# A change to a kernel

A Trainium2 kernel in raw Bass. Each change is traced through the code before it is run; then its result is given, and at the end why.

## The inputs

From the reference program:

~~~python
kernel_name = 'mk_lm_tower_d1_tok_ids768_r4_e3adf7'
~~~

The reference program's inputs, by name, type and shape:

~~~text
x: int32 [32, 128]
itok_BS_0_4999: int32 [32, 128]
mask_BS_i0_1: int32 [32, 128]
pos_BS: int32 [32, 128]
L0_tok_word_table: float32 [30522, 192]
L0_tok_domain_table: float32 [1250, 128]
L0_tok_pos_table: float32 [128, 192]
L0_tok_type_table: float32 [2, 192]
L0_tok_proj_w: float32 [192, 128]
L0_tok_proj_b: float32 [192]
L0_tok_ln_gamma: float32 [192]
L0_tok_ln_beta: float32 [192]
L0_attn_Wqr: float32 [192, 192]
L0_attn_Wqi: float32 [192, 192]
L0_attn_Wkr: float32 [192, 192]
L0_attn_Wki: float32 [192, 192]
L0_attn_Wv: float32 [192, 192]
L0_ffn_ln1_w: float32 [192]
L0_ffn_ln1_b: float32 [192]
L0_ffn_ln2_w: float32 [192]
L0_ffn_ln2_b: float32 [192]
L0_ffn_attn_qkv_w: float32 [192, 576]
L0_ffn_attn_qkv_b: float32 [576]
L0_ffn_attn_proj_w: float32 [192, 192]
L0_ffn_attn_proj_b: float32 [192]
L0_ffn_w_g: float32 [192, 8]
L0_ffn_exp_fc_w: float32 [8, 192, 768]
L0_ffn_exp_fc_b: float32 [8, 1, 768]
L0_ffn_exp_proj_w: float32 [8, 768, 192]
L0_ffn_exp_proj_b: float32 [8, 1, 192]
~~~

## The kernel

This version passes the check below. Parts that the changes do not touch are left out, as marked.

~~~python
from contextlib import ExitStack
import concourse.bass as bass
from concourse import mybir
F32 = mybir.dt.float32
F32R = mybir.dt.float32r
BF16 = mybir.dt.bfloat16
I32 = mybir.dt.int32
U32 = mybir.dt.uint32
ALU = mybir.AluOpType
ACT = mybir.ActivationFunctionType
AX = mybir.AxisListType
SEQS, SEQ, HID = 32, 128, 192
REST = HID - 128
TOKENS = SEQS * SEQ
HEADS, HEAD_DIM = 12, 16
GROUP = 4
GROUPS = SEQS // GROUP
BLOCKS = 3
JOBS = GROUP * BLOCKS
EXPERTS, TOPK, FF = 8, 2, 768
FF_CHUNKS = FF // 128
CAP = (TOPK * 5 * TOKENS) // (4 * EXPERTS)
CAP += CAP % 2
SLOTS = EXPERTS * CAP
CAP_TILES = CAP // 128
CHUNKS = [(0, 4), (4, 4), (8, 2)]
# ... lines 27 to 30 left out
def back_turns(slot):
    fills = [("probT", slot)] if slot < JOBS else []
# ... lines 33 to 35 left out
def back_fills_causal(slot):
    fills = back_turns(slot)
    for s in range(GROUP):
        fills += [("ctxT", s)] if slot == 3 * s + 5 else []
        fills += [("out", s)] if slot == 3 * s + 6 else []
        fills += [("zT", s)] if slot == 3 * s + 9 else []
    fills += [("logits", 0)] if slot == 19 else []
# ... lines 43 to 49 stand in the diff
    return projections(slot, 6) + ([("value", slot - 14)] if 14 <= slot <= 17 else [])
def prep_fills_embedding(slot):
    fills = [("domT", 0), ("domT", 1)] if slot == 12 else []
    fills += [("embed", 0), ("embed", 1)] if slot == 13 else []
    return fills + prep_fills(slot)
def prep_fills(slot):
    return [("xT", slot - 21)] if 21 <= slot <= 22 else []
class Phase:
    def __init__(self, sem, name, front, back, prep, values_per_fill):
        self.front, self.back, self.prep, self.values_per_fill = front, back, prep, values_per_fill
# ... lines 60 to 72 left out
    def named(self, what):
        if what not in self.step:
            self.step[what] = self.sem(f"{self.name}_{what}")
        return self.step[what]
class Turn:
    def __init__(self, first, front=None, back=None, prep=None, loops=1):
        self.front, self.back, self.prep, self.first = front, back, prep, first
        self.by_slot = [[(role, f) for role, some in (("front", front), ("back", back), ("prep", prep)) if some
                         for f in {"front": some[0].front, "back": some[0].back,
# ... lines 82 to 90 left out
    def groups(self, g):
        return [some and (some[0], g + some[1]) for some in (self.front, self.back, self.prep)]
    def schedule(self, g):
        shift = {"front": 0, "back": 1, "prep": -1}
        roles = {"front": self.front, "back": self.back, "prep": self.prep}
# ... lines 96 to 101 left out
def tower_kernel(nc, ids, kinds, word_table, domain_table, pos_table, kind_rows, domain_w, mag_qk, mag_v,
                 causal_qk, causal_qk_b, causal_v, ln_cols, rows, out_w, gate_w, fc_w, fc_b, pj_w, pj_b, out):
    ctx = ExitStack()
    with ctx:
# ... lines 106 to 116 left out
        resid = sb("resid", [128, SEQS, HID])
        xin = sb("xin", [128, SEQS, HID])
# ... lines 119 to 123 left out
        ln_c = sb("ln_c", [128, 8])
# ... lines 125 to 131 left out
        x_hi = sb("x_hi", [128, 2, GROUP * 128], F32R)
        x_lo = sb("x_lo", [128, GROUP * 128], F32R)
# ... lines 134 to 160 left out
        stats = sb("stats", [128, GROUP, 6])
        moments = sb("moments", [128, GROUP, 2])
# ... lines 163 to 171 left out
        out_b = work[:, 2304:2304 + HID]
        x_full = sb("x_full", [128, 2, 256])
# ... lines 174 to 197 left out
        slots_now = sb("slots_now", [128, 2, 2, CAP_TILES], I32)
# ... lines 199 to 204 left out
        mag = Phase(sem, "mag", front_fills_magnitude, back_turns, prep_fills_embedding, 2)
        cau = Phase(sem, "cau", front_fills_causal, back_fills_causal, prep_fills, 1)
        ring_full = [sem(f"ring_full{i}") for i in range(RING)]
        ring_free = [sem(f"ring_free{i}") for i in range(RING)]
        last = GROUPS - 1
        lead = Turn(0, prep=(mag, 1))
        mag_first = Turn(lead.end, front=(mag, 0), prep=(mag, 1))
        mag_loop = Turn(mag_first.end, front=(mag, 0), back=(mag, -1), prep=(mag, 1), loops=GROUPS - 2)
        mag_last = Turn(mag_loop.end, front=(mag, 0), back=(mag, -1), prep=(cau, -last))
        bridge = Turn(mag_last.end, front=(cau, 0), back=(mag, last), prep=(cau, 1))
        cau_loop = Turn(bridge.end, front=(cau, 0), back=(cau, -1), prep=(cau, 1), loops=GROUPS - 2)
        cau_last = Turn(cau_loop.end, front=(cau, 0), back=(cau, -1))
        tail = Turn(cau_last.end, back=(cau, -1))
# ... lines 218 to 235 left out
        z_kept = sem("z_kept")
# ... lines 237 to 247 left out
        slot_x = [square[:, i, :, :, :].rearrange("p h m k -> p h (m k)") for i in range(2)] + [xn[:, 0:2, :]]
        hidden = raw.rearrange("p (u f t) -> p u f t", u=2, f=FF_CHUNKS)
        OUT_RING = 5
        slot_y = z_t[:, :, :].rearrange("p c t -> p (c t)")[:, 0:OUT_RING * HID].rearrange(
            "p (t d) -> p t d", t=OUT_RING)
# ... lines 253 to 258 stand in the diff
        gap_ready = sem("gap_ready")
        gap_exp = sem("gap_exp")
        hots_made = sem("hots_made")
        hots_used = sem("hots_used")
        mapped = sem("mapped")
        map_ready = sem("map_ready")
# ... lines 265 to 276 left out
        ex_turn_full = [sem(f"ex_turn_full{i}") for i in range(2)]
        ex_turn_free = [sem(f"ex_turn_free{i}") for i in range(2)]
        ex_whole = sem("ex_whole")
        ex_high = sem("ex_high")
# ... lines 281 to 293 left out
        def apart(eng):
            eng.sem_inc(wait_ended, 1)
        @blk.sync
        def _(sp):
# ... lines 298 to 304 left out
            load(ln_c[:, :], ln_cols)
# ... lines 306 to 312 left out
            for w_src, v_src, done, after in ((mag_qk, mag_v, mag_w_loaded, None),
# ... lines 314 to 316 left out
                if after is not None:
# ... lines 318 to 324 left out
                if after is None:
# ... lines 326 to 334 left out
            with sp.Fori(0, GROUPS, 1) as g:
                sp.wait_ge(z_kept, GROUP * g + GROUP + 2)
                rows_ = token_in[bass.ds(GROUP * 128 * g, GROUP * 128), :].rearrange("(t p) d -> p t d", p=128)
                tiles = xin[:, bass.ds(GROUP * g, GROUP), :]
                sp.dma_start(rows_[:, :, 0:HID], tiles).then_inc(rows_stored, 16)
                sp.dma_start(rows_[:, :, HID:256], tiles[:, :, 128:HID]).then_inc(rows_stored, 16)
            sp.wait_ge(cau.pv_done, JOBS * GROUPS + 2)
# ... lines 342 to 353 left out
            for i in range(OUT_RING):
                sp.wait_ge(y_stored[i], 16 * EXPERTS * CAP_TILES // OUT_RING)
# ... lines 356 to 364 left out
        def _(pool):
            gp = nc.gpsimd
            gp.memset(zeros[:, :], 0.0).then_inc(const_made, 1)
            gp.memset(half[:, :], -0.5)
            gp.memset(kind_hot[:, :], 1.0)
            gp.memset(ident[:, :], 0.0)
            gp.memset(causal[:, :], 0.0)
            gp.iota(kind_sc[:, 0:1], pattern=[[0, 1]], base=-1, channel_multiplier=2,
                    allow_small_or_imprecise_dtypes=True)
            gp.iota(kind_sc[:, 1:2], pattern=[[0, 1]], base=1, channel_multiplier=-1,
                    allow_small_or_imprecise_dtypes=True)
            gp.memset(below[:, :], 1.0)
            gp.memset(ones_b[:, :], 1.0)
            gp.memset(one_f[:, :], 1.0)
            gp.memset(vals[:, :, :, :], 0.0).then_inc(const_made, 1)
            pool.wait_ge(const_made, 2)
            gp.affine_select(out=ident[:, :], in_=ident[:, :], compare_op=ALU.not_equal, fill=1.0, base=0,
                             pattern=[[-1, 128]], channel_multiplier=1)
            gp.affine_select(out=below[:, :], in_=below[:, :], compare_op=ALU.is_gt, fill=0.0, base=0,
                             pattern=[[1, 128]], channel_multiplier=-1)
            gp.affine_select(out=causal[:, :], in_=causal[:, :], compare_op=ALU.is_ge, fill=MASKED, base=0,
                             pattern=[[-1, 128]], channel_multiplier=1)
            gp.memset(vals[:, :, :, HEAD_DIM:HEAD_DIM + 1], 1.0).then_inc(ident_ready, 1)
            pool.wait_ge(const_loaded, CONST)
            def power(n, src, dst, eps, p, name, base):
                k = p.named(name + "_eps")
                gp.tensor_scalar(dst, src, eps, None, ALU.add).then_inc(k, 1)
                pool.wait_ge(k, n + 1)
                gp.tensor_tensor(dst, dst, half[:, 0:dst.shape[1]], ALU.pow).then_inc(p.named(name), 1)
            def gathers(g):
                pool.wait_ge(mag.named("emb_affine0"), g + 1)
                gp.tensor_copy(id_now[:, :, :], id_all[:, :, bass.ds(GROUP * g, GROUP)]).then_inc(id_copied, 1)
                pool.wait_ge(id_copied, g + 1)
                apart(pool)
                for table, dst, done, i in ((domain_table, got_dom, dom_got, 1), (word_table, got_word, word_got, 0),
                                            (pos_table, got_pos, pos_got, 2)):
                    for s in range(GROUP):
                        gp.indirect_dma_start(dst[:, s, :], None, table[:, :],
                                              bass.IndirectOffsetOnAxis(id_now[:, i, s:s + 1], 0)
                                              ).then_inc(done, 16)
            def embedding_norms(g):
                pool.wait_ge(mag.named("emb_moments"), g + 1)
                apart(pool)
                power(g, moments[:, :, 1], rstd[:, 0, :], WORD_EPS, mag, "emb_rstd", 0)
                pool.wait_ge(mag.named("x_moments"), g + 1)
                apart(pool)
                power(g, moments[:, :, 1], rstd[:, 1, :], LN_EPS, mag, "x_rstd", 0)
            def negate_max_roots(g):
                for s in range(GROUP):
                    pool.wait_ge(mag.named("max_root_done"), GROUP * g + s + 1)
                    apart(pool)
                    gp.tensor_scalar(neg_max[:, s, :], row_root[:, s, :], -1.0, None,
                                     ALU.mult).then_inc(mag.neg_max_done, 1)
            def take_row(u, t):
                c, (t0, nt) = next((c, at) for c, at in enumerate(CHUNKS) if at[0] <= t < sum(at))
                gp.indirect_dma_start(slot_x[c][:, t - t0, :], None, token_in[:, :],
                                      bass.IndirectOffsetOnAxis(slots_now[:, u, 0, t:t + 1], 0)
                                      ).then_inc(x_loaded[c], 16)
            def put_row(e, u, t):
                pool.wait_ge(y_free[t % 2], e * (CAP_TILES // 2) + t // 2 + 2)
                apart(pool)
                gp.indirect_dma_start(token_out[:, :], bass.IndirectOffsetOnAxis(slots_now[:, u, 1, t:t + 1], 0),
                                      slot_y[:, t % OUT_RING, :], None, bounds_check=TOPK * TOKENS - 1,
                                      oob_is_err=False).then_inc(y_stored[t % OUT_RING], 16)
            def slots_at_hand(a, table, e, u, done):
                gp.tensor_copy(slots_now[:, u, a, :], table[:, bass.ds(e * CAP_TILES, CAP_TILES)]).then_inc(done, 1)
# ... lines 431 to 441 stand in the diff
                        slots_at_hand(0, slot_src, e + 1, 1 - u, src_copied)
                    slots_at_hand(1, slot_dst, e, u, dst_copied)
                    for t in range(CAP_TILES):
                        for c, (t0, nt) in enumerate(CHUNKS):
                            if more and t == t0:
                                pool.wait_ge(x_turned[c], e + 2)
                                apart(pool)
# ... lines 449 to 456 left out
            def layer_norm_scales(g):
                n = g
                pool.wait_ge(cau.named("moments"), n + 1)
                apart(pool)
                power(n, moments[:, :, 1], rstd[:, 0, :], LN_EPS, cau, "first_rstd", 0)
                k = cau.named("second_var")
                pool.wait_ge(cau.named("first_rstd"), n + 1)
                gp.tensor_tensor(rstd[:, 2, :], moments[:, :, 1], rstd[:, 0, :], ALU.mult).then_inc(k, 1)
                pool.wait_ge(k, 2 * n + 1)
                gp.tensor_tensor(rstd[:, 3, :], rstd[:, 2, :], rstd[:, 0, :], ALU.mult).then_inc(k, 1)
                pool.wait_ge(k, 2 * n + 2)
                apart(pool)
                power(n, rstd[:, 3, :], rstd[:, 1, :], LN_EPS, cau, "second_rstd", 0)
            def negate_max(g):
                for s in range(GROUP):
                    pool.wait_ge(cau.scores_free, 2 * (JOBS * g + 3 * s + 3) + 2)
                    apart(pool)
                    gp.tensor_scalar(neg_max[:, s, :], row_max[:, s, :], -0.25, None,
                                     ALU.mult).then_inc(cau.neg_max_done, 1)
            def z_scale(g, s):
                n = GROUP * g + s
                pool.wait_ge(cau.named("z_moments"), n + 1)
                apart(pool)
# ... lines 480 to 486 stand in the diff
                if back and back[0] is cau:
                    for s in range(GROUP):
                        z_scale(back[1], s)
                        keep_z(back[1], s)
                if prep and prep[0] is mag:
                    gathers(prep[1])
                    embedding_norms(prep[1])
                elif prep:
                    layer_norm_scales(prep[1])
                if front:
                    (negate_max_roots if front[0] is mag else negate_max)(front[1])
# ... lines 498 to 507 left out
            gp.iota(number, pattern=[[1, 128]], base=0, channel_multiplier=0,
                    allow_small_or_imprecise_dtypes=True)
            gp.iota(token_no, pattern=[[0, TOPK], [128, SEQS]], base=1, channel_multiplier=1,
# ... lines 511 to 513 left out
        def _(pe):
            for i in range(RING):
                pe.sem_inc(ring_free[i], 1)
            for p in (mag, cau):
# ... lines 518 to 520 left out
            def transpose(dst, src, n=128):
                return pe.transpose(dst, src, ident[0:n, 0:n])
# ... lines 523 to 533 left out
            def fill(p, g, f, place, d):
# ... lines 535 to 544 left out
                elif kind == "proj":
# ... lines 546 to 548 left out
                    col = slice(128 * b, 128 * b + 128)
                    last = split_product(dst, (x_hi[:, 0, :], x_lo[:, :], x_hi[:, 1, :]),
                                         (w_hi[:, 0, m, col], w_lo[:, 0, m, col], w_hi[:, 1, m, col],
                                          w_lo[:, 1, m, col]), False)
                elif kind == "value":
                    for t in range(p.values_per_fill):
                        k = 128 * (p.values_per_fill * s + t)
                        tok = slice(k, k + 128)
# ... lines 557 to 594 left out
                elif kind == "probT":
                    pe.wait_ge(p.exp_done, JOBS * (g - 1) + s + 1)
# ... lines 597 to 603 left out
            def scores(p, g, j, d):
                s, b = divmod(j, 3)
                if j == 0:
                    taken_out(p, d, ("proj", 8 if p is mag else 5), None)
                width = 256 if p is mag else 128
                for pair in range(2):
                    pe.wait_ge(p.scores_free, 2 * (JOBS * g + j) + pair + 1)
                    products = ((q_hi, k_hi), (q_lo, k_hi), (q_hi, k_lo))[::1 if p is mag else 2]
                    for a, (q, k) in enumerate(products):
                        for h in (2 * pair, 2 * pair + 1):
                            r = slice(32 * h, 32 * h + 32)
# ... lines 615 to 629 left out
            def one_pass(turn, number):
                front, back, prep = turn.groups(number)
                by_slot, places = turn.schedule(number)
                for slot in range(PASS_SLOTS):
                    for p, g, f in by_slot[slot]:
                        fill(p, g, f, places[f], places)
                    if back and 1 <= slot <= JOBS:
                        values_product(*back, slot - 1, places)
                    if front and slot >= JOBS:
                        scores(*front, slot - JOBS, places)
# ... lines 640 to 658 left out
            for q in range(chunks):
                pe.wait_ge(hots_made, q + 1)
                k, at = divmod(q, chunks // TOPK)
                for j in range(PAIRS_AT_ONCE):
                    last = pe.matmul(ps_scores[:, 2 + k, 0:HIGH], low_hot[:, q % HOT_RING, j, :],
                                     high_hot[:, q % HOT_RING, j, :], start=(at == 0 and j == 0),
                                     stop=(at == chunks // TOPK - 1 and j == PAIRS_AT_ONCE - 1))
                last.then_inc(hots_used, 1)
            for i in range(2):
                pe.sem_inc(ex_turn_free[i], 1)
                pe.sem_inc(y_free[i], 1)
                pe.sem_inc(pj_used[i], 1)
            for i in range(FC_RING):
                pe.sem_inc(gelu_done[i], 1)
            for c in range(3):
                pe.sem_inc(x_turned[c], 1)
# ... lines 675 to 693 stand in the diff
                    pe.wait_ge(gelu_done[i], e * 6 + 2 * c + f_ // FC_RING + 1)
                    col = slice(128 * f_, 128 * f_ + 128)
                    split_product(ps_scores[:, i, tok], (x_hi[:, 0, tok], x_lo[:, tok], x_hi[:, 1, tok]),
                                  (fc_hi[:, u, 0, col], fc_lo[:, u, 0, col], fc_hi[:, u, 1, col],
                                   fc_lo[:, u, 1, col]), False
                                  ).then_inc(fc_full[i], 1)
            def second_layer(r, u, e, c):
                t0, nt = CHUNKS[c]
# ... lines 702 to 705 left out
                for t in range(t0, t0 + nt):
                    i, n = t % 2, e * (CAP_TILES // 2) + t // 2
                    pe.wait_ge(y_free[i], n + 1)
                    tok = slice(128 * (t - t0), 128 * (t - t0) + 128)
                    for f_ in range(FF_CHUNKS):
                        last = pe.matmul(ps_ring[:, i, 0:HID], hidden[:, c % 2, f_, tok], pj_w_sb[:, u, f_, :],
# ... lines 712 to 733 left out
        def _(act):
            sc = nc.scalar
            def split_weights_high(loaded, done, m):
                act.wait_ge(loaded, 6 * 16)
                raw_qk, raw_v = raw_weights(m)
                sc.activation(w_hi[:, :, 0:m, :], raw_qk, ACT.Copy).then_inc(done, 1)
                sc.activation(v_hi[:, :, :], raw_v, ACT.Copy).then_inc(done, 1)
            def fill(p, f, place, d):
# ... lines 742 to 747 left out
                tok = slice(128 * s, 128 * s + 128)
                if kind == "xT":
                    two = slice(256 * s, 256 * s + 256)
                    by_chunk = src.rearrange("p (s c t) -> p c s t", s=2, c=2)
                    if p is mag:
                        sc.activation(x_hi[:, :, two].rearrange("p c (s t) -> p c s t", s=2), by_chunk,
                                      ACT.Copy).then_inc(p.high_done, 1)
                    else:
# ... lines 756 to 758 left out
                        for c in range(2):
                            last = sc.activation(x_full[:, c, :].rearrange("p (s t) -> p s t", s=2),
                                                 by_chunk[:, c, :, :], ACT.Identity, bias=ln_c[:, 2 + c:3 + c],
                                                 scale=ln_c[:, c:c + 1])
                        last.then_inc(p.high_done, 1)
                elif kind == "proj":
                    m, b = divmod(s, 3)
                    dst = q_hi[:, b, :, :] if m == 0 else k_hi[:, b, :, m - 1, :]
                    if m == 0 and p is cau:
                        dst = q_whole[:, b, :, :]
                    view = src.rearrange("p (s k) -> p s k", s=GROUP)
                    if p is mag:
                        sc.activation(dst, view, ACT.Copy).then_inc(p.high_done, 1)
                    else:
                        sc.activation(dst, view, ACT.Identity, bias=qk_b[:, s:s + 1]).then_inc(p.high_done, 1)
                elif kind == "value":
                    if p is mag:
                        sc.activation(vals[:, 2 * s:2 * s + 2, :, 0:HEAD_DIM],
                                      src[:, 0:2 * HID].rearrange("p (s h d) -> p s h d", s=2, h=HEADS),
                                      ACT.Copy).then_inc(ring_free[i], 1)
                elif kind == "domT":
                    sc.activation(dom_t[:, 2 * s:2 * s + 2, :], src[:, 0:256].rearrange("p (s t) -> p s t", s=2),
                                  ACT.Copy).then_inc(ring_free[i], 1)
                elif kind == "ctxT":
                    sc.activation(ctxn_t, src[:, 0:256].rearrange("p (c t) -> p c t", c=2),
                                  ACT.Copy).then_inc(ring_free[i], 1)
                elif kind == "zT":
                    sc.activation(z_t[:, 0, tok], src[:, 0:128], ACT.Identity, bias=ln_c[:, 6:7],
                                  scale=ln_c[:, 4:5]).then_inc(z_used, 1)
                    sc.activation(z_t[0:REST, 1, tok], src[0:REST, 128:256], ACT.Identity,
                                  bias=ln_c[0:REST, 7:8], scale=ln_c[0:REST, 5:6]).then_inc(ring_free[i], 1)
                elif kind == "logits":
                    sc.activation(gate_t, src[0:EXPERTS, :],
                                  ACT.Copy).then_inc(ring_free[i], 1)
            def exps(p, gb, j):
                s, b = divmod(j, 3)
                if b == 0:
                    act.wait_ge(p.neg_max_done, GROUP * gb + s + 1)
                    if p is mag:
                        act.wait_ge(mag.named("root_done"), GROUP * gb + s + 1)
                for h in range(4):
                    last = sc.activation(probs[:, j, h, :], probs[:, j, h, :], ACT.Exp,
# ... lines 801 to 806 stand in the diff
                    act.wait_ge(mag.scores_full, 2 * (JOBS * g + j) + pair + 1)
                    h = slice(2 * pair, 2 * pair + 2)
                    sc.activation(square[:, j % 2, h, :, :].rearrange("p h m k -> p h (m k)"),
                                  ps_scores[:, h, 0:256], ACT.Square).then_inc(mag.scores_free, 1)
            def roots(g, s):
                act.wait_ge(mag.max_done, JOBS * g + 3 * s + 3 + 2)
                sc.activation(row_root[:, s, :], row_max[:, s, :], ACT.Sqrt, scale=1.0 / HEAD_DIM
                              ).then_inc(mag.named("max_root_done"), 1)
                sc.activation(probs[:, 3 * s:3 * s + 3, :, :], probs[:, 3 * s:3 * s + 3, :, :],
                              ACT.Sqrt, scale=1.0 / HEAD_DIM).then_inc(mag.named("root_done"), 1)
            def copy_ctx(p, gb, s):
                act.wait_ge(p.pv_done, JOBS * gb + 3 * s + 3 + 2)
                sc.activation(ctx_t[:, :, :], ps_ctx[:, 0:384].rearrange("p (b q) -> p b q", b=3),
                              ACT.Copy).then_inc(p.ctx_copied, 1)
            def one_pass(turn, number):
                front, back, prep = turn.groups(number)
# ... lines 823 to 839 stand in the diff
                        if j >= 4 and (j - 4) % 3 == 0:
                            roots(front[1], (j - 4) // 3)
                    if turn is mag_last and slot == 18:
                        split_weights_high(cau_w_loaded, cau_w_high, 2)
                if front and front[0] is mag:
                    roots(front[1], 3)
# ... lines 846 to 857 left out
            act.wait_ge(gap_ready, 1)
            sc.activation(gap[:, 1, :], gap[:, 0, :], ACT.Exp).then_inc(gap_exp, 1)
            def expert_weights_high(e, u):
                act.wait_ge(raw_loaded, 48 * e + 48)
                apart(act)
# ... lines 863 to 879 stand in the diff
                    i = f_ % FC_RING
                    act.wait_ge(fc_full[i], e * 6 + 2 * c + f_ // FC_RING + 1)
                    apart(act)
                    sc.activation(hidden[:, c % 2, f_, 0:128 * nt], ps_scores[:, i, 0:128 * nt], ACT.Gelu,
                                  bias=fc_bias[:, e, f_:f_ + 1]).then_inc(gelu_done[i], 1)
# ... lines 885 to 902 left out
            for t in range(0, SEQS, 4):
                act.wait_ge(token_done, t + 4)
                act.dma_start(out[t:t + 4].rearrange("t p d -> p t d"), resid[:, t:t + 4, :]).then_inc(out_stored, 16)
            act.wait_ge(out_stored, 16 * (SEQS // 4))
        @blk.vector
        def _(dve):
            ve = nc.vector
            f = lambda a: a.bitcast(F32)
            def split_weights_low(loaded, high, done, m):
# ... lines 912 to 914 left out
                ve.tensor_tensor(w_lo[:, :, 0:m, :], raw_qk, f(w_hi[:, :, 0:m, :]),
                                 ALU.subtract).then_inc(done, 1)
                ve.tensor_tensor(v_lo[:, :, :], raw_v, f(v_hi[:, :, :]), ALU.subtract).then_inc(done, 1)
# ... lines 918 to 921 left out
            def fill(p, g, fl, place):
# ... lines 923 to 926 left out
                two = slice(256 * s, 256 * s + 256)
                hl = slice(REST, 128)
                if kind == "xT":
                    dve.wait_ge(p.high_done, high_count(p, g + 1 if kind == "xT" else g, fl))
                    if p is mag:
                        by_chunk = src.rearrange("p (s c t) -> p c s t", s=2, c=2)
                        halves = lambda a: a.rearrange("p (s t) -> p s t", s=2)
                        ve.tensor_tensor(halves(x_lo[:, two]), by_chunk[:, 0, :, :], halves(f(x_hi[:, 0, two])),
                                         ALU.subtract)
                        ve.tensor_tensor(halves(x_hi[hl, 1, two]), by_chunk[hl, 1, :, :],
                                         halves(f(x_hi[hl, 1, two])), ALU.subtract).then_inc(free, 1)
                    else:
                        ve.tensor_copy(x_hi[:, :, two], x_full[:, :, :]).then_inc(p.named("x_high"), 1)
                        dve.wait_ge(p.named("x_high"), 2 * (g + 1) + s + 1)
                        ve.tensor_tensor(x_lo[:, two], x_full[:, 0, :], f(x_hi[:, 0, two]), ALU.subtract)
                        ve.tensor_tensor(x_hi[hl, 1, two], x_full[hl, 1, :], f(x_hi[hl, 1, two]),
                                         ALU.subtract).then_inc(free, 1)
                elif kind == "proj":
# ... lines 945 to 951 left out
                    if p is mag:
                        ve.tensor_tensor(lo, view, f(hi), ALU.subtract).then_inc(free, 1)
                    elif m == 0:
# ... lines 955 to 957 left out
                        ve.scalar_tensor_tensor(out=hi, in0=f(lo), scalar=qk_b[:, 6:7], in1=whole,
                                                op0=ALU.mult, op1=ALU.add).then_inc(free, 1)
                    else:
                        ve.scalar_tensor_tensor(out=lo, in0=view, scalar=qk_b[:, s:s + 1], in1=f(hi),
                                                op0=ALU.add, op1=ALU.subtract).then_inc(free, 1)
                elif kind == "value" and p is cau:
                    dve.wait_ge(ring_full[i], n + 1)
                    ve.tensor_tensor(vals[:, s, :, 0:HEAD_DIM],
                                     src[:, 0:HID].rearrange("p (h d) -> p h d", h=HEADS),
                                     row_c[:, 2, :].rearrange("p (h d) -> p h d", h=HEADS),
                                     ALU.add).then_inc(free, 1)
                elif kind == "embed":
                    dve.wait_ge(ring_full[i], n + 1)
                    pair = got_word[:, 2 * s:2 * s + 2, :]
                    ve.tensor_tensor(pair, src[:, 0:2 * HID].rearrange("p (s d) -> p s d", s=2), pair,
                                     ALU.add).then_inc(free, 1)
                elif kind == "probT":
                    dve.wait_ge(ring_full[i], n + 1)
                    dve.wait_ge(p.pv_done, JOBS * (g - 1) + s + 1)
                    ve.tensor_copy(prob_t[:, s % 2, :, :], src.rearrange("p (h q) -> p h q", h=4)
                                   ).then_inc(free, 1)
                elif kind == "ctx":
# ... lines 980 to 988 left out
                    if p is mag:
                        ve.tensor_tensor(resid[:, t, :], resid[:, t, :], ctx_n[:, 0:HID], ALU.add
                                         ).then_inc(p.ctx_done, 1)
                    else:
                        ve.tensor_copy(ctx_n[:, HID:256], ctx_n[:, 128:HID]).then_inc(p.named("ctx_dup"), 1)
                elif kind == "out":
                    t = GROUP * (g - 1) + s
                    dve.wait_ge(ring_full[i], n + 1)
                    ve.tensor_tensor(out_b, src[:, 0:HID], row_c[:, 3, :], ALU.add).then_inc(free, 1)
# ... lines 998 to 1004 stand in the diff
                    dve.wait_ge(p.named("z_stats"), t + 1)
                    apart(dve)
                    ve.bn_aggr(z_moments[:, :], z_stats[:, :]).then_inc(p.named("z_moments"), 1)
                elif kind == "logitsT":
                    dve.wait_ge(ring_full[i], n + 1)
                    ve.tensor_copy(logits[:, bass.ds(GROUP * (g - 1), GROUP), :],
                                   src[:, 0:GROUP * EXPERTS].rearrange("p (t e) -> p t e", t=GROUP)
                                   ).then_inc(free, 1)
            def high_count(p, g, fl):
                kind, s = fl
                per = 2 + (9 if p is mag else 6)
                return per * g + (s if kind == "xT" else 2 + s) + 1
            def normalise_z(p, gb, s):
# ... lines 1018 to 1022 left out
                ve.tensor_scalar(z[:, s % 2, :], xin[:, t, :], z_moments[:, 0:1], rstd[:, 4, 0:1],
                                 ALU.subtract, ALU.mult).then_inc(z_ready, 1)
            def maxima(p, g, j):
                s, b = divmod(j, 3)
                for pair in range(2):
                    if p is mag:
                        dve.wait_ge(mag.scores_free, 2 * (JOBS * g + j) + pair + 1 + 2)
                    else:
                        dve.wait_ge(cau.scores_full, 2 * (JOBS * g + j) + pair + 1)
                    apart(dve)
                    for h in (2 * pair, 2 * pair + 1):
                        if p is mag:
# ... lines 1035 to 1037 left out
                        last = ve.tensor_tensor_reduce(out=probs[:, j, h, :], in0=a, in1=c, scale=1.0,
                                                       scalar=-3.0e38, op0=ALU.add, op1=ALU.max,
                                                       accum_out=row_max[:, s, 4 * b + h:4 * b + h + 1])
                    if p is cau:
                        last.then_inc(cau.scores_free, 1)
                if p is mag:
                    last.then_inc(p.max_done, 1)
            def lay_kinds(g):
                ve.tensor_scalar(kind_hot[0:2, :], kind_i[:, bass.ds(512 * g, 512)], kind_sc[:, 0:1],
                                 kind_sc[:, 1:2], ALU.mult, ALU.add).then_inc(mag.named("kinds_done"), 1)
            def add_positions(g):
                dve.wait_ge(word_got, 16 * GROUP * (g + 1))
                dve.wait_ge(pos_got, 16 * GROUP * (g + 1))
                ve.tensor_tensor(got_word[:, :, :], got_word[:, :, :], got_pos[:, :, :], ALU.add
                                 ).then_inc(mag.named("pos_added"), 1)
                dve.wait_ge(mag.named("pos_added"), g + 1)
            def group_moments(p, src, g, name):
                for s in range(GROUP):
                    last = ve.bn_stats(stats[:, s, :], src(s))
                last.then_inc(p.named(name + "_stats"), 1)
                dve.wait_ge(p.named(name + "_stats"), g + 1)
                apart(dve)
                for s in range(GROUP):
                    last = ve.bn_aggr(moments[:, s, :], stats[:, s, :])
                last.then_inc(p.named(name), 1)
            def scale_tile(dst, src, s, r):
                return ve.tensor_scalar(dst, src, moments[:, s, 0:1], rstd[:, r, s:s + 1], ALU.subtract, ALU.mult)
            def dup_view(a):
                return a.unsqueeze(1).to_broadcast([128, 2, REST])
            def embedding_step(g, slot, places):
                tiles = resid[:, bass.ds(GROUP * g, GROUP), :]
                if slot == 11:
                    lay_kinds(g)
                elif slot == 12:
                    add_positions(g)
                elif slot == 14:
                    i, n = places[("embed", 1)]
                    dve.wait_ge(ring_free[i], n + 2)
                    apart(dve)
                    group_moments(mag, lambda s: got_word[:, s, :], g, "emb_moments")
                elif slot == 15:
                    dve.wait_ge(mag.named("emb_moments"), g + 1)
                    dve.wait_ge(mag.named("emb_rstd"), g + 1)
                    for s in range(GROUP):
                        last = scale_tile(got_word[:, s, :], got_word[:, s, :], s, 0)
                    last.then_inc(mag.named("emb_scaled"), 1)
                elif slot in (16, 17):
                    i_row, op, src = ((0, ALU.mult, got_word[:, :, :]), (1, ALU.add, tiles))[slot - 16]
                    dve.wait_ge(mag.named("emb_affine0" if i_row else "emb_scaled"), g + 1 + i_row)
                    ve.tensor_tensor(tiles, src, row_c[:, i_row, :].unsqueeze(1).to_broadcast([128, GROUP, HID]),
                                     op).then_inc(mag.named(f"emb_affine{i_row}"), 1)
                elif slot == 18:
                    dve.wait_ge(mag.named("emb_affine1"), g + 1)
                    apart(dve)
                    group_moments(mag, lambda s: resid[:, GROUP * g + s, :], g, "x_moments")
                elif slot in (19, 20):
                    if slot == 19:
                        dve.wait_ge(mag.named("x_moments"), g + 1)
                        dve.wait_ge(mag.named("x_rstd"), g + 1)
                    for s in (2 * (slot - 19), 2 * (slot - 19) + 1):
                        t = GROUP * g + s
                        scale_tile(xn[:, s, 0:128], resid[:, t, 0:128], s, 1)
# ... lines 1100 to 1123 stand in the diff
                        ve.tensor_scalar(xn[:, s, 128:256].rearrange("p (c d) -> p c d", c=2),
                                         dup_view(xin[:, t, 128:HID]), r, None, ALU.mult).then_inc(cau.x_ready, 1)
            def one_pass(turn, number):
                front, back, prep = turn.groups(number)
                by_slot, places = turn.schedule(number)
                for slot in range(PASS_SLOTS):
                    for p, g, fl in by_slot[slot]:
                        fill(p, g, fl, places[fl])
                    if back and back[0] is cau and slot >= 7 and (slot - 7) % 3 == 0 and (slot - 7) // 3 < GROUP:
                        normalise_z(*back, (slot - 7) // 3)
                    if front and slot >= JOBS:
                        maxima(*front, slot - JOBS)
                    if turn is mag_last and slot == 18:
                        split_weights_low(cau_w_loaded, cau_w_high, cau_w_split, 2)
                    if prep and prep[0] is mag:
                        embedding_step(prep[1], slot, places)
                    elif prep:
                        causal_input_step(prep[1], slot)
            count = [0]
            def step(ins):
                count[0] += 1
                ins.then_inc(route, 1)
                dve.wait_ge(route, count[0])
            def route_tokens():
# ... lines 1148 to 1155 left out
                ve.tensor_tensor(gap[:, 0, :], best[:, :, 1], best[:, :, 0], ALU.subtract).then_inc(gap_ready, 1)
# ... lines 1157 to 1166 left out
                for e in range(EXPERTS):
                    last = ve.tensor_tensor_scan(rank_e[:, :, e], one_f[:, :], total[:, :, e], 0.0,
                                                 ALU.mult, ALU.add)
                step(last)
                step(ve.tensor_tensor(rank_e[:, :, :], rank_e[:, :, :], total, ALU.subtract))
                step(ve.tensor_tensor(rank_e[:, :, :], rank_e[:, :, :],
                                      ps_scores[:, 0, :].rearrange("p (t e) -> p t e", e=EXPERTS), ALU.add))
# ... lines 1174 to 1176 left out
                step(ve.tensor_reduce(ranks, rank_e[:, :, :], AX.X, ALU.add))
                step(ve.tensor_scalar(keeps, ranks, float(CAP), None, ALU.is_lt))
                step(ve.tensor_scalar(slot_f[:, 0, :], keeps, -float(SLOTS), float(SLOTS), ALU.mult, ALU.add))
                step(ve.tensor_tensor(slot_f[:, 0, :], slot_f[:, 0, :], ranks, ALU.add))
                step(ve.scalar_tensor_tensor(out=slot_f[:, 0, :], in0=chosen, scalar=float(CAP),
                                             in1=slot_f[:, 0, :], op0=ALU.mult, op1=ALU.add))
# ... lines 1183 to 1188 left out
                for q in range(pairs // PAIRS_AT_ONCE):
                    if q >= HOT_RING:
                        dve.wait_ge(hots_used, q - HOT_RING + 1)
                    some = slice(PAIRS_AT_ONCE * q, PAIRS_AT_ONCE * (q + 1))
# ... lines 1193 to 1203 left out
                step(ve.tensor_tensor(token, second, ps_scores[:, 2, 0:HIGH], ALU.add))
                ve.tensor_scalar(slot_src[:, :], token, -1.0, 0.0, ALU.add, ALU.max).then_inc(map_ready, 1)
                step(ve.tensor_scalar(second, second, 0.0, float(TOKENS), ALU.is_gt, ALU.mult))
                step(ve.tensor_scalar(empty, token, 0.0, float(4 * TOKENS), ALU.is_equal, ALU.mult))
                step(ve.tensor_tensor(token, token, second, ALU.add))
                step(ve.tensor_tensor(token, token, empty, ALU.add))
                ve.tensor_scalar(slot_dst[:, :], token, -1.0, None, ALU.add).then_inc(map_ready, 1)
                dve.wait_ge(gap_exp, 1)
                step(ve.tensor_scalar(gap[:, 2, :], gap[:, 1, :], 1.0, None, ALU.add))
# ... lines 1213 to 1215 left out
            def experts():
                dve.wait_ge(bias_loaded, 16 * (1 + EXPERTS))
                def split_weights(e, u):
                    dve.wait_ge(raw_loaded, 48 * e + 48)
                    dve.wait_ge(fc_high, e + 1)
                    ve.tensor_tensor(fc_lo[:, u, :, :], raw_fc, f(fc_hi[:, u, :, :]), ALU.subtract
                                     ).then_inc(raw_split, 1)
# ... lines 1223 to 1236 stand in the diff
                        i, n = t % 2, e * (CAP_TILES // 2) + t // 2
                        dve.wait_ge(y_full[i], n + 1)
                        o = t % OUT_RING
                        if not (isinstance(e, int) and e == 0 and t < OUT_RING):
                            dve.wait_ge(y_stored[o], e * (16 * CAP_TILES // OUT_RING) + 16 * (t // OUT_RING))
                        ve.tensor_tensor(slot_y[:, o, :], ps_ring[:, i, 0:HID], pj_bias[:, e, :], ALU.add
# ... lines 1243 to 1262 left out
            def combine():
                for t in range(SEQS + 1):
                    if t < SEQS:
                        q, at = divmod(t, TAKE_TILES)
                        dve.wait_ge(rows_taken[q % TAKE_RING], 16 * TOPK * (q // TAKE_RING + 1))
                        ve.scalar_tensor_tensor(out=resid[:, t, :], in0=taken[:, q % TAKE_RING, 0, at, :],
                                                scalar=weight[:, 0, t:t + 1], in1=resid[:, t, :],
                                                op0=ALU.mult, op1=ALU.add).then_inc(first_added, 1)
                    if t > 0:
                        b = t - 1
                        q, at = divmod(b, TAKE_TILES)
                        dve.wait_ge(first_added, b + 1)
                        ve.scalar_tensor_tensor(out=resid[:, b, :], in0=taken[:, q % TAKE_RING, 1, at, :],
                                                scalar=weight[:, 1, b:b + 1], in1=resid[:, b, :],
                                                op0=ALU.mult, op1=ALU.add).then_inc(token_done, 1)
# ... lines 1278 to 1302 left out
def kernel(**inputs):
# ... lines 1304 to 1307 left out
    tok, attn, ffn = "L0_tok_", "L0_attn_", "L0_ffn_"
# ... lines 1309 to 1352 left out
~~~

## The check

Each version is built for the chip and then run in the instruction-level simulator with its race detector on. The run must end, and the outputs must be finite and agree with the reference within bounds. A version can fail by a data race, a semaphore race, a deadlock, NaN or inf, wrong values, a read of memory that it has not written, or a refusal by the build. The simulator fills memory that was never written with NaN and refuses most reads of bytes that still belong to an earlier tile. The race detector takes semaphore waits and drains, with what follows from them, as order. Queue order serves between TensorE's matmuls and transposes, except in the row-tile case below; on another engine it does not order a compute instruction's write after an earlier compute instruction's read, whatever the distance. It also counts as data races, when nothing orders them, two engines on one PSUM bank and 32-partition quadrant, reads included; two matmuls from different row tiles of one tiling mode into one bank and quadrant; and two Pool instructions in which different Q7 cores both read or both write the same 16 partitions, the cores being counted from each operand's start partition. A wait on an engine's compute instruction covers its earlier compute instructions. Most reads of SBUF or PSUM bytes last written under another tensor's name are refused, padding included.

## Change 1, to the kernel above

~~~diff
--- before.py
+++ after.py
@@ -43,7 +43,7 @@
     fills += [("logitsT", 0)] if slot == 20 else []
     return fills
 def projections(slot, count):
-    return [("proj", k) for k in range(count) if max(0, k - 1) == slot]
+    return [("proj", k) for k in range(count) if max(0, k - 2) == slot]
 def front_fills_magnitude(slot):
     return projections(slot, 9) + ([("value", slot - 14)] if 14 <= slot <= 15 else [])
 def front_fills_causal(slot):
@@ -253,6 +253,9 @@
         TAKE_TILES, TAKE_RING = 4, 4
         taken = raw.rearrange("p (r k t d) -> p r k t d", r=TAKE_RING, k=TOPK, t=TAKE_TILES)
         ps_x = [ps_ring[:, 2, :], ps_ctx[:, :]]
+        TURNS = [len(range(i, CAP_TILES // 2, 2)) for i in range(2)]
+        def turn_place(e, m):
+            return m % 2, e * TURNS[m % 2] + m // 2
         route = sem("route")
         hot_ready = sem("hot_ready")
         ranked = sem("ranked")
@@ -431,11 +434,12 @@
                 pool.wait_ge(done, e + 1)
                 apart(pool)
             def move_rows():
-                pool.wait_ge(map_ready, 2)
+                pool.wait_ge(map_ready, 1)
                 slots_at_hand(0, slot_src, 0, 0, src_copied)
                 pool.wait_ge(rows_stored, 2 * 16 * GROUPS)
                 for t in range(CAP_TILES):
                     take_row(0, t)
+                pool.wait_ge(map_ready, 2)
                 pool.wait_ge(zero_filled, 16 * ZERO_FILLS)
                 def expert(e, u, more):
                     if more:
@@ -480,7 +484,11 @@
                 power(n, z_moments[:, 1:2], rstd[:, 4, 0:1], LN_EPS, cau, "z_rstd", 0)
             def keep_z(g, s):
                 n = GROUP * g + s
+                gp.tensor_tensor(resid[:, n, :], resid[:, n, :], xin[:, n, :], ALU.add
+                                 ).then_inc(cau.named("resid_added"), 1)
+                pool.wait_ge(cau.named("resid_added"), n + 1)
                 pool.wait_ge(z_ready, n + 1)
+                apart(pool)
                 gp.tensor_copy(xin[:, n, :], z[:, s % 2, :]).then_inc(z_kept, 1)
             def one_pass(turn, number):
                 front, back, prep = turn.groups(number)
@@ -675,19 +683,24 @@
             def turn_x(e, c):
                 t0, nt = CHUNKS[c]
                 pe.wait_ge(x_loaded[c], e * (16 * nt) + 16 * nt)
-                for t in range(t0, t0 + nt):
-                    i, n = t % 2, e * (CAP_TILES // 2) + t // 2
+                for m in range(t0 // 2, (t0 + nt) // 2):
+                    i, n = turn_place(e, m)
                     pe.wait_ge(ex_turn_free[i], n + 1)
-                    transpose(ps_x[i][:, 0:128], slot_x[c][:, t - t0, 0:128])
-                    transpose(ps_x[i][:, 128:256], slot_x[c][:, t - t0, 128:256]).then_inc(ex_turn_full[i], 1)
+                    for t in (2 * m, 2 * m + 1):
+                        for part in range(2):
+                            at = 256 * (t % 2) + 128 * part
+                            last = transpose(ps_x[i][:, at:at + 128],
+                                             slot_x[c][:, t - t0, 128 * part:128 * part + 128])
+                    last.then_inc(ex_turn_full[i], 1)
                 pe.transpose(ps_scores[0:32, 3, 0:128], slot_x[c][:, nt - 1, 0:32], ident[:, :]
                              ).then_inc(x_turned[c], 1)
             def first_layer(u, e, c):
                 t0, nt = CHUNKS[c]
                 if c == 0:
                     pe.wait_ge(raw_split, e + 2)
-                for t in (t0 + nt - 2, t0 + nt - 1):
-                    pe.wait_ge(ex_turn_free[t % 2], e * (CAP_TILES // 2) + t // 2 + 2)
+                for m in range(t0 // 2, (t0 + nt) // 2):
+                    i, n = turn_place(e, m)
+                    pe.wait_ge(ex_turn_free[i], n + 2)
                 tok = slice(0, 128 * nt)
                 for f_ in range(FF_CHUNKS):
                     i = f_ % FC_RING
@@ -801,6 +814,7 @@
                                          bias=neg_max[:, s, 4 * b + h:4 * b + h + 1],
                                          scale=1.0 if p is mag else 0.25)
                 last.then_inc(p.exp_done, 1)
+            early = {"mag": 0, "cau": 6}
             def squares(g, j):
                 act.wait_ge(mag.max_done, JOBS * g + j + 1)
                 for pair in range(2):
@@ -823,17 +837,19 @@
                 by_slot, places = turn.schedule(number)
                 for slot in range(PASS_SLOTS):
                     fills = list(by_slot[slot])
-                    if slot == 0 and back:
-                        if front:
+                    for turn_of in range(2):
+                        if slot == 0 and back and front:
                             p, _, f = fills.pop(0)
                             fill(p, f, places[f], places)
-                        exps(*back, 0)
-                    if back and slot + 1 < JOBS:
-                        exps(*back, slot + 1)
+                        j = slot + turn_of
+                        if back and j < JOBS and j >= early[back[0].name] and (turn_of or slot == 0):
+                            exps(*back, j)
                     for p, _, f in fills:
                         fill(p, f, places[f], places)
                     if back and slot >= 3 and slot % 3 == 0 and slot // 3 <= GROUP:
                         copy_ctx(*back, slot // 3 - 1)
+                    if front and front[0] is cau and 17 <= slot < 17 + early["cau"]:
+                        exps(*front, slot - 17)
                     if front and front[0] is mag and slot >= JOBS:
                         j = slot - JOBS
                         squares(front[1], j)
@@ -863,17 +879,20 @@
                 sc.activation(fc_hi[:, u, :, :], raw_fc, ACT.Copy).then_inc(fc_high, 1)
             def whole_x(e, c):
                 t0, nt = CHUNKS[c]
-                for t in range(t0, t0 + nt):
-                    i, n = t % 2, e * (CAP_TILES // 2) + t // 2
+                for m in range(t0 // 2, (t0 + nt) // 2):
+                    i, n = turn_place(e, m)
                     act.wait_ge(ex_turn_full[i], n + 1)
-                    if t > 0:
-                        act.wait_ge(ex_turn_free[(t - 1) % 2], e * (CAP_TILES // 2) + (t - 1) // 2 + 2)
+                    if m == 0:
+                        act.wait_ge(ex_turn_free[0], e * TURNS[0] + 1)
                     else:
-                        act.wait_ge(ex_turn_free[1], e * (CAP_TILES // 2) + 1)
-                    sc.activation(x_full[:, 0, 0:128], ps_x[i][:, 0:128], ACT.Identity, bias=ln_c[:, 6:7],
-                                  scale=ln_c[:, 4:5])
-                    sc.activation(x_full[:, 1, 0:128], ps_x[i][:, 128:256], ACT.Identity, bias=ln_c[:, 7:8],
-                                  scale=ln_c[:, 5:6]).then_inc(ex_whole, 1)
+                        before, n = turn_place(e, m - 1)
+                        act.wait_ge(ex_turn_free[before], n + 2)
+                    by_part = ps_x[i].rearrange("p (t c k) -> p c t k", t=2, c=2)
+                    for part in range(2):
+                        last = sc.activation(x_full[:, part, :].rearrange("p (t k) -> p t k", t=2),
+                                             by_part[:, part, :, :], ACT.Identity,
+                                             bias=ln_c[:, 6 + part:7 + part], scale=ln_c[:, 4 + part:5 + part])
+                    last.then_inc(ex_whole, 1)
             def gelus(e, c):
                 nt = CHUNKS[c][1]
                 for f_ in range(FF_CHUNKS):
@@ -998,7 +1017,6 @@
                     dve.wait_ge(free, n + 2)
                     ve.tensor_tensor(xin[:, t, :], xin[:, t, :], out_b, ALU.add
                                      ).then_inc(p.named("layer_sum"), 1)
-                    ve.tensor_tensor(resid[:, t, :], resid[:, t, :], out_b, ALU.add)
                     dve.wait_ge(p.named("layer_sum"), t + 1)
                     apart(dve)
                     ve.bn_stats(z_stats[:, :], xin[:, t, :]).then_inc(p.named("z_stats"), 1)
@@ -1100,24 +1118,31 @@
                         scale_tile(xn[:, s, 128:256].rearrange("p (c d) -> p c d", c=2),
                                    dup_view(resid[:, t, 128:HID]), s, 1).then_inc(mag.x_ready, 1)
             def causal_input_step(g, slot):
-                if slot == 16:
-                    if isinstance(g, int):
+                stats_done, in_done = cau.named("moments_stats"), cau.named("x_in")
+                if slot in (14, 15):
+                    if isinstance(g, int) and slot == 14:
                         dve.wait_ge(mag.ctx_done, GROUP * (g + 1))
-                    group_moments(cau, lambda s: resid[:, GROUP * g + s, :], g, "moments")
-                elif slot == 18:
-                    dve.wait_ge(cau.named("moments"), g + 1)
-                    dve.wait_ge(cau.named("first_rstd"), g + 1)
-                    k = cau.named("x_in")
+                    for s in (2 * (slot - 14), 2 * (slot - 14) + 1):
+                        last = ve.bn_stats(stats[:, s, :], resid[:, GROUP * g + s, :])
+                    last.then_inc(stats_done, 1)
+                elif slot == 16:
+                    dve.wait_ge(stats_done, 2 * g + 2)
+                    apart(dve)
                     for s in range(GROUP):
-                        t = GROUP * g + s
-                        last = scale_tile(xin[:, t, :], resid[:, t, :], s, 0)
-                    last.then_inc(k, 1)
-                    dve.wait_ge(k, g + 1)
-                    tiles = bass.ds(GROUP * g, GROUP)
-                    ve.tensor_tensor(resid[:, tiles, :], resid[:, tiles, :], xin[:, tiles, :], ALU.add)
-                elif slot == 20:
-                    dve.wait_ge(cau.named("second_rstd"), g + 1)
-                    for s in range(GROUP):
+                        last = ve.bn_aggr(moments[:, s, :], stats[:, s, :])
+                    last.then_inc(cau.named("moments"), 1)
+                elif slot in (17, 18):
+                    if slot == 17:
+                        dve.wait_ge(cau.named("moments"), g + 1)
+                        dve.wait_ge(cau.named("first_rstd"), g + 1)
+                    for s in (2 * (slot - 17), 2 * (slot - 17) + 1):
+                        last = scale_tile(xin[:, GROUP * g + s, :], resid[:, GROUP * g + s, :], s, 0)
+                    last.then_inc(in_done, 1)
+                elif slot in (19, 20):
+                    if slot == 19:
+                        dve.wait_ge(in_done, 2 * g + 2)
+                        dve.wait_ge(cau.named("second_rstd"), g + 1)
+                    for s in (2 * (slot - 19), 2 * (slot - 19) + 1):
                         t = GROUP * g + s
                         r = rstd[:, 1, s:s + 1]
                         ve.tensor_scalar(xn[:, s, 0:128], xin[:, t, 0:128], r, None, ALU.mult)
@@ -1223,14 +1248,14 @@
                 def split_x(e, c):
                     t0, nt = CHUNKS[c]
                     hl = slice(REST, 128)
-                    for t in range(t0, t0 + nt):
-                        tok = slice(128 * (t - t0), 128 * (t - t0) + 128)
-                        dve.wait_ge(ex_whole, e * CAP_TILES + t + 1)
-                        ve.tensor_copy(x_hi[:, :, tok], x_full[:, :, 0:128]).then_inc(ex_high, 1)
-                        dve.wait_ge(ex_high, e * CAP_TILES + t + 1)
-                        ve.tensor_tensor(x_lo[:, tok], x_full[:, 0, 0:128], f(x_hi[:, 0, tok]), ALU.subtract)
-                        ve.tensor_tensor(x_hi[hl, 1, tok], x_full[hl, 1, 0:128], f(x_hi[hl, 1, tok]),
-                                         ALU.subtract).then_inc(ex_turn_free[t % 2], 1)
+                    for m in range(t0 // 2, (t0 + nt) // 2):
+                        tok = slice(128 * (2 * m - t0), 128 * (2 * m - t0) + 256)
+                        dve.wait_ge(ex_whole, e * (CAP_TILES // 2) + m + 1)
+                        ve.tensor_copy(x_hi[:, :, tok], x_full[:, :, :]).then_inc(ex_high, 1)
+                        dve.wait_ge(ex_high, e * (CAP_TILES // 2) + m + 1)
+                        ve.tensor_tensor(x_lo[:, tok], x_full[:, 0, :], f(x_hi[:, 0, tok]), ALU.subtract)
+                        ve.tensor_tensor(x_hi[hl, 1, tok], x_full[hl, 1, :], f(x_hi[hl, 1, tok]),
+                                         ALU.subtract).then_inc(ex_turn_free[m % 2], 1)
                 def add_bias(e, c):
                     t0, nt = CHUNKS[c]
                     for t in range(t0, t0 + nt):
~~~

### Trace

1. Hunks in diff order.
- `projections`: slot `max(0, k - 2)`; ring order of "proj" fills.
- `TURNS`, `turn_place`: counts on `ex_turn_full/free`.
- `move_rows`: wait on `map_ready` split into 1 and 2.
- `keep_z`: Pool adds `xin` into `resid`, new semaphore `resid_added`.
- `turn_x`, `first_layer`: two tiles per PSUM bank.
- `early`, ACT `one_pass`: six causal exps moved into the front's pass, second pop at slot 0.
- `whole_x`: 256-wide `x_full`.
- "out" fill: DVE loses its `resid` add.
- `causal_input_step`: spread over slots 14 to 20, semaphores stepping 2 per group.
- `split_x`: two tiles at a time.

2. Projections. k=0,1,2 land in slot 0, k=3 in slot 1, k=8 in slot 6. Can slot 0 lock? PE fills proj0, proj1, proj2, then probT0, each when its ring place is free. ACT pops proj0, runs exps 0 (magnitude back), pops proj1, runs exps 1, then takes proj2. The exps wait on `neg_max_done`, which Pool produces in the pass before. DVE takes proj0..2, each behind `high_done`. No engine waits on something it issues later. `scores` still waits for the last projection through `taken_out`. Writing `q_hi` earlier is behind a PE fill issued after the old scores, and a wait on it covers those. The two pops always find projections, since front fills are listed first.

3. `turn_place`. CAP = 1280, CAP_TILES = 10, m = 0..4, TURNS = [3, 2]. Expert 0: (0,0),(1,0),(0,1),(1,1),(0,2). Expert 1: (0,3),(1,2),(0,4),(1,3),(0,5). Counts are contiguous per bank. PE waits for n+1 with one initial increment, and DVE adds one per use by `ex_turn_free[m % 2]`. Expert 7 starts at 21 and 14, after 7·3 and 7·2 uses.

4. Chunks: (0,4) gives m=0,1; (4,4) gives 2,3; (8,2) gives 4. `first_layer` waits for n+2 on each m, the DVE release of that very use. For m=4 that is 3e+4 on bank 0, right.

5. `x_full` is one buffer. Is it overwritten while DVE reads? For m>0 ACT waits for the release of m-1. For m=0 it waits for `e * TURNS[0] + 1` = 3e+1; the last use of the expert before is n=3(e-1)+2, whose release makes 3(e-1)+4 = 3e+1. Equal. At e=0 the initial count serves, and the earlier `gap_ready` wait on ACT covers DVE's causal reads.

6. Layout: PE writes at `256 * (t % 2) + 128 * part`; ACT reads "(t c k)". These agree, ending at column 512, one 2 KiB bank. The full widths of `ps_ctx` and `ps_ring` are declared in lines left out; `ps_ctx[:, 0:384]` shows a slice of something wider than the old use needed. Four fp32 transposes in one bank only overwrite, and the clearing of bits leaves data alone, as the Trainium skill's PSUM page says. ACT reads the bank after the last transpose, and PE returns only after DVE's release, which follows `ex_whole`. No collision.

7. `split_x`: `ex_whole` and `ex_high` step five per expert, waits `e*5+m+1`. tok for m=3 is 256:512, for m=4 0:256. The copy to `x_hi` is waited for before the subtractions. Is `x_hi` still read by the previous chunk's matmuls? That needs `turn_x` of the next chunk behind `first_layer`; the driver order is left out, but the old code needed it too, and more PSUM depth changes nothing if PE issues them so.

8. `map_ready`. Increment 1 is on the write of `slot_src`, increment 2 on `slot_dst`, with waited steps between. Only the first can meet ≥1. `slot_dst` is copied inside `expert`, after the wait for 2. The open question: the gathers now write `slot_x` (`square`, `xn[:, 0:2]`) while DVE still handles `second`, `token`, `empty`. Where those views sit is left out, so nothing printed shows an overlap. This stays as residual risk.

9. `keep_z`. Value: old resid + xin_norm + out_b; new resid + (xin_norm + out_b), as `xin` already holds the sum. The same up to rounding. RAW: `z_scale` waits on `z_moments`, a DVE instruction after `layer_sum`. The WAR of Pool's copy into `xin` against its own add is closed by `resid_added` n+1, and against DVE's `normalise_z` by `z_ready`. Both Pool operands start at partition 0, SBUF only. DVE's later reads in `combine` come after rows stored behind `z_kept`, gathers by Pool, and the PE and ACT chain. `resid` tiles that DVE touches meanwhile belong to the prep group, different tiles.

10. Removed DVE `resid` add: `out_b` is reused only after the `layer_sum` wait, which covers its reader.

11. `causal_input_step`. `moments_stats`: two per group, wait 2g+2. For g=0: 2, g=1: 4, g=7: 16. `stats` rewritten at slot 14 needs the old `bn_aggr` complete: slot 17's wait on `moments` covers it. `moments` rewritten at slot 16 needs `scale_tile` reads done: slot 19 waits `in_done` 2g+2; Pool's reads are covered by `second_rstd`. `rstd[:, 0]` is rewritten by Pool after moments of g+1, a later DVE instruction. The slot 14 `ctx_done` wait is 4 for g=0 in `mag_last` and 8 for g=1 in the bridge, both long met. Slot 15 follows in the same queue.

12. Early exps. ACT at slot 17+j, j=0..5, waits on `neg_max_done` 4g+s+1. Pool gives s=0 after the back's z work (`z_ready` at DVE slot 16), layer-norm scales (moments at slot 16) and `scores_free` through j=2 (slot 14). DVE's slot 16 needs nothing of ACT beyond slot 16. For s=1, ACT slot 20 needs DVE slot 17. DVE slots 17 and 19 need Pool's `rstd`, computed before `negate_max`. No cycle. `normalise_z` for s=3 needs `z_scale(3)`, after `keep_z(2)` whose `z_ready` comes at slot 13.

13. Exp counts: in the front pass j=0..5, in the next pass j≥6, from slot 5 (turn_of 1) to slot 10. j=6 at slot 5 precedes probT6 at slot 6. `exp_done` order stays 0..11 per group; the tail does 6..11, and the bridge runs all twelve of mag on another semaphore. `probs[j]` is complete before: three jobs are covered by `scores_free` 2(12g+3s+3)+2. `neg_max` for the next group is written after PE scores that follow probT11, which waited for all exps.

14. `xn` written at slots 19 and 20 instead of 20: its last PE reads (xT of the prior pass) are covered by the waits DVE made on `high_done` for those fills. xT at 21 follows on `x_ready`.

15. Weighing: no printed line gives a race, a cycle or a wrong count. The riskiest access is the early gather into `slot_x`; Pool's add to `resid` is closed by `z_moments` and `resid_added`. The forecast is a pass, with the unseen scratch views as the main doubt, which would show as a data race.

Verdict before the run: it passes the check (chance of passing: 77 in 100).

### Result

The version passed the check.

## Why change 1 passed

A near version failed with a data race:

~~~text
RaceCondition: Single-core race (core 0)
WRITE(xin) without proper synchronization with prior op READ(xin) which is Pool instruction #207, but this WRITE is only synchronized with Pool instructions through #206.
Prior Instruction I-497 :  PL TensorTensor out=[dt.float32@resid_set:R[Pool_tmp_502][[6144, 128], [1, 192]]] in=[dt.float32@resid_set:R[Pool_tmp_502][[6144, 128], [1, 192]], dt.float32@xin_set:R[Pool_tmp_504][[6144, 128], [1, 192]]] op=AluOpType.add 
Current Instruction I-508 :  PL TensorCopy out=[dt.float32@xin_set:R[Pool_tmp_504][[6144, 128], [1, 192]]] in=[dt.float32@z_set:[[384, 128], [1, 192]]]  update:S[z_kept]++1
~~~

From that version to this one:

~~~diff
--- before.py
+++ after.py
@@ -485,5 +485,7 @@
             def keep_z(g, s):
                 n = GROUP * g + s
-                gp.tensor_tensor(resid[:, n, :], resid[:, n, :], xin[:, n, :], ALU.add)
+                gp.tensor_tensor(resid[:, n, :], resid[:, n, :], xin[:, n, :], ALU.add
+                                 ).then_inc(cau.named("resid_added"), 1)
+                pool.wait_ge(cau.named("resid_added"), n + 1)
                 pool.wait_ge(z_ready, n + 1)
                 apart(pool)
~~~

The place that could most easily have broken is `keep_z`. Change 1 moves the residual add from DVE to Pool, so Pool now reads `xin[:, n, :]` in `gp.tensor_tensor(resid[:, n, :], resid[:, n, :], xin[:, n, :], ALU.add` and then overwrites the same bytes in `gp.tensor_copy(xin[:, n, :], z[:, s % 2, :])`. Under the stated check, queue order on an engine other than TensorE does not order a compute instruction's write after an earlier compute instruction's read. The line that keeps it right is `pool.wait_ge(cau.named("resid_added"), n + 1)`, met only by the increment on the add itself; n = GROUP * g + s rises by one per call, so the threshold is exact.

The near version lacks that increment and wait. Its message names the pair: I-497, the Pool TensorTensor reading `xin`, is Pool instruction #207, and I-508, the TensorCopy writing `xin`, is synchronized only through #206. The wait on `z_ready` stood there too and did not cover the add: `normalise_z`, which raises `z_ready`, needs `rstd[:, 4, 0:1]` from `z_scale`, an instruction issued before the add.

Before the change Pool did not read `xin` in `keep_z`, and both adds into `resid`, one of `xin` and one of `out_b`, ran on DVE, so this pair did not exist.

On a chip. No chip run of this version is shown, and a pass in the simulator leaves that open.

The trace in hindsight. The forecast was right. Step 9 decided it: "closed by `resid_added` n+1" names the protecting wait, and the near version's message confirms the hazard. Step 15 is less exact, crediting "Pool's add to `resid`" to `z_moments` and `resid_added`; the wait orders the read of `xin` before the copy. Step 12's "`z_ready` at DVE slot 16" is the last of four: `normalise_z` runs at slots 7, 10, 13 and 16, and Pool's z work for the back group ends with s=3. Its no-cycle finding stands. Steps 6, 7 and 8 rested partly on left-out lines: the declared PSUM widths, the expert driver order and the scratch views. The pass settles step 8's doubt about early gathers for the simulator only.

To carry over. When an instruction moved onto Pool reads a buffer that a later Pool instruction overwrites, look for a wait on an increment carried by that reader or a later Pool compute instruction, or for an explicit drain between the two; a wait that depends only on earlier Pool work does not order the pair for the race detector.
